# A change to a kernel

A Trainium2 kernel in Tile for eight cores. Each change is traced through the code before it is run; then its result is given, and at the end why.

## The inputs

From the reference program:

~~~python
kernel_name = 'mk_macaron_d1_jaxref_r8_d07b52'
~~~

The reference program's inputs, by name, type and shape, before any split over the cores:

~~~text
L0_attn_x: bfloat16 [4, 1024, 128]
L0_attn_w_qkv: bfloat16 [128, 384]
L0_attn_w_proj: bfloat16 [128, 128]
L0_ffn_router_w: bfloat16 [128, 14]
L0_ffn_rms_w: bfloat16 [14, 128]
L0_ffn_w1: bfloat16 [14, 128, 256]
L0_ffn_w2: bfloat16 [14, 256, 128]
L0_ffn_rms_w_s: bfloat16 [2, 128]
L0_ffn_w1_s: bfloat16 [2, 128, 256]
L0_ffn_w2_s: bfloat16 [2, 256, 128]
~~~

## The kernel

This version passes the check below.

~~~python
import math
import ml_dtypes
import numpy as np
import concourse.bass as bass
from concourse import mybir
from concourse.libnrt import PhysicalAddress, get_dma_mask_from_physical, logical_to_physical_core_id
F32 = mybir.dt.float32
BF16 = mybir.dt.bfloat16
U32 = mybir.dt.uint32
ACT = mybir.ActivationFunctionType
ALU = mybir.AluOpType
AX = mybir.AxisListType
EPS = 1e-5
RMS_EPS = 1.1920929e-07
GATE_EPS = 1e-9
NODE = 128
CHIP = 8
H, DH = 16, 8
FAR = -1024.0
EXP_RANGE = 82.0
SHIFT = -3.0
SCALE = DH ** -0.5
def input_shard_spec():
    return {"L0_attn_x": (("core_a", "core_b"), None, None)}
def _bf(a):
    return np.asarray(a, np.float32).astype(ml_dtypes.bfloat16)
def _split3(v):
    v = np.asarray(v, np.float64)
    hi = _bf(v).astype(np.float64)
    mid = _bf(v - hi).astype(np.float64)
    lo = _bf(v - hi - mid).astype(np.float64)
    return hi, mid, lo
def _tables():
    plain = np.array([2.0 ** (-0.5 * (i + 1)) for i in range(H)])
    hi, mid, lo = _split3(plain / SCALE)
    kc = np.zeros((2, 128, 8, 2, 64), np.float32)
    qc = np.zeros((2, 128, 512), np.float32)
    mk = np.zeros((2, 128, 64), np.float32)
    sc = np.zeros((128, 8), np.float32)
    tk = np.zeros((2, 1024), np.float32)
    tq = np.zeros((2, 128, 4), np.float32)
    u = np.arange(512)
    for par in range(2):
        tok_own = 2 * u + par
        tok_peer = 2 * u + 1 - par
        for r in range(4):
            for s, tok in enumerate((tok_own, tok_peer)):
                t2 = tok.reshape(8, 64)
                for j in range(3):
                    kc[par, 32 * r + 8 + j, :, s, :] = 8 * (t2 // 8)
                    kc[par, 32 * r + 11 + j, :, s, :] = t2 % 8
                for j in range(16):
                    kc[par, 32 * r + 16 + j, :, s, :] = (t2 % 128) // 8 == j
            qc[par, 32 * r + 14] = 8 * (tok_own // 8) + 4
            qc[par, 32 * r + 15] = 1
            for j in range(16):
                qc[par, 32 * r + 16 + j] = np.where(j > (tok_own % 128) // 8, FAR, 0.0)
        w = np.arange(64)
        ktok = np.concatenate([2 * w + par, 2 * w + 1 - par])
        qtok = 2 * w + par
        mk[par] = (ktok[:, None] <= qtok[None, :])
        tk[par] = np.stack([tok_own.reshape(8, 64), tok_peer.reshape(8, 64)], 1).reshape(-1)
        tq[par] = tok_own.reshape(4, 128).T
    for g in range(4):
        for r in range(4):
            h = 4 * g + r
            for j in range(2):
                sc[32 * r + 8 + 3 * j, g] = hi[h]
                sc[32 * r + 9 + 3 * j, g] = mid[h]
                sc[32 * r + 10 + 3 * j, g] = lo[h]
            sc[32 * r + 14, 4 + g] = -hi[h]
            sc[32 * r + 15, 4 + g] = SHIFT / SCALE
    kc = kc.reshape(2, 128, 1024)
    lim = ((EXP_RANGE - 6.0 * plain) / (SCALE * 128 * 1.03)) ** 2
    gt = np.zeros((128, 130), np.float32)
    gt[:, 0:128] = np.kron(np.eye(16), np.ones((8, 8)))
    gt[:, 128] = np.repeat(lim ** 8, 8)
    gt[:, 129] = 1.0
    return kc, qc, mk, sc, tk, tq, gt, plain
def kernel(tc, ins, outs):
    nc = tc.nc
    x_in = ins["L0_attn_x"]
    out = outs[0]
    kc_np, qc_np, mk_np, sc_np, tk_np, tq_np, gt_np, slopes = _tables()
    kc_d = nc.inline_tensor(_bf(kc_np), name="kc_tab")
    qc_d = nc.inline_tensor(_bf(qc_np), name="qc_tab")
    mk_d = nc.inline_tensor(_bf(mk_np), name="mk_tab")
    idf_d = nc.inline_tensor(np.eye(128, dtype=np.float32), name="idf_tab")
    idb_d = nc.inline_tensor(_bf(np.eye(128)), name="idb_tab")
    sc_d = nc.inline_tensor(sc_np, name="sc_tab")
    tk_d = nc.inline_tensor(tk_np, name="tk_tab")
    tq_d = nc.inline_tensor(tq_np, name="tq_tab")
    gt_d = nc.inline_tensor(gt_np, name="gt_tab")
    misc_np = np.zeros((128, 24), np.float32)
    misc_np[:, 0:14] = np.arange(14)[None, :]
    misc_np[:, 16:20] = -0.5
    misc_d = nc.inline_tensor(misc_np, name="misc_tab")
    par = nc.sync.partition_id() % 2
    with (
        tc.sbuf_pool(name="const", bufs=1) as cp,
        tc.sbuf_pool(name="big", bufs=1) as bp,
        tc.sbuf_pool(name="work", bufs=2) as wp,
        tc.sbuf_pool(name="abuf", bufs=14) as ap_,
        tc.sbuf_pool(name="gbuf", bufs=4) as gp_,
        tc.sbuf_pool(name="pbuf", bufs=10) as pp_,
        tc.psum_pool(name="ps", bufs=1) as ps,
    ):
        class Bank:
            def __init__(self, tag, offset, bufs):
                self.kw = dict(tag=tag, offset=offset, bufs=bufs)
            def tile(self, shape, dtype, name):
                return ps.tile(shape, dtype, name=name, **self.kw)
        pz = Bank("z", 0, 2)
        pS = Bank("S", 0, 3)
        pye = Bank("ye", 8192, 2)
        pacc = Bank("acc", 12288, 1)
        pm = Bank("m", 14336, 1)
        tl = cp.tile([128, 8], F32, name="tl")
        nc.vector.memset(tl[:], 0.0)
        nc.scalar.activation(tl[:], tl[:], ACT.Silu)
        warm = cp.tile([128, 512], BF16, name="warm")
        nc.vector.memset(warm[:], 0.0)
        vaug = bp.tile([128, 8, 16, 32], BF16, name="vaug")
        nc.gpsimd.memset(vaug[:], 1.0)
        obuf = bp.tile([128, 4, 4, 2, 128], BF16, name="obuf")
        nc.vector.memset(obuf[:], 0.0)
        xt = bp.tile([128, 4, 128], BF16, name="xt")
        xv = x_in[0].rearrange("(t p two) d -> two p t d", two=2, p=128)
        nc.sync.dma_start(xt[:], xv[bass.ds(par, 1)].squeeze(0))
        rms_b = cp.tile([16, 128], BF16, name="rms_b")
        nc.scalar.dma_start(rms_b[0:2, :], ins["L0_ffn_rms_w_s"][:])
        nc.scalar.dma_start(rms_b[2:16, :], ins["L0_ffn_rms_w"][:])
        idb = cp.tile([128, 128], BF16, name="idb")
        nc.scalar.dma_start(idb[:], idb_d[:])
        misc = cp.tile([128, 24], F32, name="misc")
        nc.sync.dma_start(misc[:], misc_d[:])
        w1 = bp.tile([128, 16, 256], BF16, name="w1")
        w2 = bp.tile([128, 16, 2, 128], BF16, name="w2")
        nc.scalar.dma_start(w1[:, 0:2], ins["L0_ffn_w1_s"][:].rearrange("e d f -> d e f"))
        nc.sync.dma_start(w1[:, 2:6], ins["L0_ffn_w1"][0:4].rearrange("e d f -> d e f"))
        idf = cp.tile([128, 128], F32, name="idf")
        nc.scalar.dma_start(idf[:], idf_d[:])
        rw_b = cp.tile([128, 14], BF16, name="rw_b")
        nc.scalar.dma_start(rw_b[:], ins["L0_ffn_router_w"][:])
        for a, b in ((4, 10), (10, 14)):
            nc.sync.dma_start(w1[:, 2 + a:2 + b], ins["L0_ffn_w1"][a:b].rearrange("e d f -> d e f"))
        nc.scalar.dma_start(w2[:, 0:2], ins["L0_ffn_w2_s"][:].rearrange("e (p c) d -> p e c d", c=2))
        for a, b in ((0, 4), (4, 10), (10, 14)):
            nc.sync.dma_start(w2[:, 2 + a:2 + b], ins["L0_ffn_w2"][a:b].rearrange("e (p c) d -> p e c d", c=2))
        wqkv = bp.tile([128, 3, 4, 4, 8], BF16, name="wqkv")
        nc.sync.dma_start(wqkv[:], ins["L0_attn_w_qkv"][:].rearrange("d (t g r k) -> d t g r k", t=3, g=4, r=4))
        qc = bp.tile([128, 512], BF16, name="qc")
        nc.sync.dma_start(qc[:], qc_d[:][bass.ds(par, 1)].squeeze(0))
        kc = bp.tile([128, 2, 512], BF16, name="kc")
        nc.sync.dma_start(kc[:], kc_d[:].rearrange("two p (s n) -> two p s n", s=2)[bass.ds(par, 1)].squeeze(0))
        sc = cp.tile([128, 8], F32, name="sc")
        nc.sync.dma_start(sc[:], sc_d[:])
        gtab = cp.tile([128, 130], F32, name="gtab")
        nc.sync.dma_start(gtab[:], gt_d[:])
        mk = cp.tile([128, 64], BF16, name="mk")
        nc.sync.dma_start(mk[:], mk_d[:][bass.ds(par, 1)].squeeze(0))
        wpj = bp.tile([128, 128], BF16, name="wpj")
        nc.sync.dma_start(wpj[:], ins["L0_attn_w_proj"][:])
        def warmup(n):
            for _ in range(n):
                wz = pz.tile([128, 2, 512], F32, name="wz")
                nc.tensor.matmul(wz[:, 0], warm[:, 0:128], warm[:], start=True, stop=True)
        rmsT = cp.tile([128, 16], F32, name="rmsT")
        w1s = bp.tile([128, 16, 256], BF16, name="w1s")
        wqa = bp.tile([128, 2, 4, 4, 32], BF16, name="wqa")
        hown = bp.tile([128, 2, 256], BF16, name="hown")
        hpeer = bp.tile([128, 2, 256], BF16, name="hpeer")
        kaug = bp.tile([128, 4, 2, 512], BF16, name="kaug")
        qaug = bp.tile([128, 4, 512], BF16, name="qaug")
        x1 = bp.tile([128, 4, 128], F32, name="x1")
        x2 = bp.tile([128, 4, 128], F32, name="x2")
        def prep_w1(e, eng):
            eng.tensor_scalar(w1s[:, e], w1[:, e], rmsT[:, e:e + 1], None, ALU.mult)
        def ln_stats(src, n):
            mv = wp.tile([128, n, 2], F32, name="mv%d" % n)
            st = wp.tile([128, n, 6], F32, name="st%d" % n)
            for t in range(n):
                nc.vector.bn_stats(st[:, t], src[:, t])
            for t in range(n):
                nc.vector.bn_aggr(mv[:, t], st[:, t])
            return mv
        class Pre:
            pass
        def g_norm(p, src, n):
            mv = ln_stats(src, n)
            ab = wp.tile([128, 2, n], F32, name="ab%d" % n)
            nc.vector.tensor_scalar(ab[:, 1], mv[:, :, 1], 1.0 + RMS_EPS, RMS_EPS * EPS, ALU.mult, ALU.add)
            pw = wp.tile([128, 2, n], F32, name="pw%d" % n)
            nc.gpsimd.tensor_tensor(pw[:, 1], ab[:, 1], misc[:, 16:16 + n], ALU.pow)
            nc.vector.tensor_scalar(ab[:, 0], mv[:, :, 1], EPS, None, ALU.add)
            nc.gpsimd.tensor_tensor(pw[:, 0], ab[:, 0], misc[:, 16:16 + n], ALU.pow)
            yield
            xs = wp.tile([128, n, 128], F32, name="xs%d" % n)
            for t in range(n):
                nc.vector.tensor_scalar(xs[:, t], src[:, t], mv[:, t, 0:1], pw[:, 1, t:t + 1], ALU.subtract, ALU.mult)
            yield
            tp = pm.tile([128, n, 128], F32, name="tp%d" % n)
            for t in range(n):
                nc.tensor.transpose(tp[:, t], xs[:, t], idf[:])
                if n == 4:
                    warmup(1)
            if n == 4:
                warmup(2)
            h16 = wp.tile([128, 128 * n], BF16, name="h16_%d" % n)
            p.h16 = [h16[:, 256 * i:256 * i + 256] for i in range(n // 2)]
            tpf = tp[:].rearrange("p t n -> p (t n)")
            for i in range(n // 2):
                nc.vector.tensor_copy(p.h16[i], tpf[:, 256 * i:256 * i + 256])
            p.n = n
            p.hi = h16
            p.lo = wp.tile([128, 128 * n], BF16, name="lo%d" % n)
            nc.vector.tensor_tensor(p.lo[:], tpf, h16[:], ALU.subtract)
            p.ir = wp.tile([128, n], F32, name="ir%d" % n)
            nc.vector.tensor_tensor(p.ir[:], pw[:, 0], ab[:, 1], ALU.mult)
            nc.vector.tensor_tensor(p.ir[:], p.ir[:], pw[:, 1], ALU.mult)
        def g_gates(p):
            n = p.n
            W = lambda shape, dt, name: wp.tile(shape, dt, name="%s_%d" % (name, n))
            lp = pm.tile([128, n, 14], F32, name="lp%d" % n)
            for t in range(n):
                nc.tensor.matmul(lp[:, t], p.hi[:, 128 * t:128 * t + 128], rw_b[:], start=True, stop=False)
                nc.tensor.matmul(lp[:, t], p.lo[:, 128 * t:128 * t + 128], rw_b[:], start=False, stop=True)
            lg = W([128, n, 14], F32, "lg")
            nc.vector.tensor_tensor(lg[:], lp[:], p.ir[:].unsqueeze(2).to_broadcast([128, n, 14]), ALU.mult)
            m8 = W([128, n, 8], F32, "m8")
            i8 = W([128, n, 8], U32, "i8")
            for t in range(n):
                nc.vector.max(m8[:, t], lg[:, t])
            ee = W([128, n, 2, 14], F32, "ee")
            d = W([128, n, 14], F32, "d")
            nc.vector.tensor_tensor(d[:], lg[:], m8[:, :, 0:1].to_broadcast([128, n, 14]), ALU.subtract)
            for t in range(n):
                nc.vector.max_index(i8[:, t], m8[:, t], lg[:, t])
            yield
            th = W([128, n, 14], F32, "th")
            nc.scalar.activation(th[:], d[:], ACT.Tanh, scale=0.5)
            idx = W([128, n, 2], F32, "idx")
            nc.vector.tensor_copy(idx[:], i8[:, :, 0:2])
            io = misc[:, 0:14].unsqueeze(1).to_broadcast([128, n, 14])
            o1 = W([128, n, 14], F32, "o1")
            o2 = W([128, n, 14], F32, "o2")
            nc.vector.tensor_tensor(o1[:], io, idx[:, :, 0:1].to_broadcast([128, n, 14]), ALU.is_equal)
            nc.vector.tensor_tensor(o2[:], io, idx[:, :, 1:2].to_broadcast([128, n, 14]), ALU.is_equal)
            yield
            nc.vector.tensor_scalar(th[:], th[:], -1.0, 1.0, ALU.mult, ALU.add)
            nc.vector.tensor_tensor(o1[:], o1[:], o2[:], ALU.add)
            rc = W([128, n, 14], F32, "rc")
            nc.vector.reciprocal(rc[:], th[:])
            nc.vector.tensor_scalar(ee[:, :, 0], rc[:], 2.0, -1.0, ALU.mult, ALU.add)
            nc.vector.tensor_tensor(ee[:, :, 1], ee[:, :, 0], o1[:], ALU.mult)
            yield
            sm = W([128, n, 2], F32, "sm")
            nc.vector.tensor_reduce(sm[:], ee[:], AX.X, ALU.add)
            dn = W([128, n], F32, "dn")
            nc.vector.scalar_tensor_tensor(dn[:], sm[:, :, 0], GATE_EPS, sm[:, :, 1], ALU.mult, ALU.add)
            nc.vector.reciprocal(dn[:], dn[:])
            p.gt = W([128, n, 16], F32, "gt")
            nc.vector.memset(p.gt[:, :, 0:2], 0.5)
            nc.vector.scalar_tensor_tensor(p.gt[:, :, 2:16], ee[:, :, 1], 0.5, dn[:].unsqueeze(2).to_broadcast([128, n, 14]), ALU.mult, ALU.mult)
        def run(*gens):
            for g in gens:
                for _ in g:
                    pass
        def u_z(k, h16):
            z = pz.tile([128, 2, 2, 256], F32, name="z")
            for e in range(2):
                for c in range(2):
                    nc.tensor.matmul(z[:, e, c], w1s[:, 2 * k + e, c::2], h16, start=True, stop=True)
            a = ap_.tile([128, 2, 2, 256], BF16, name="a")
            nc.scalar.activation(a[:], z[:], ACT.Silu)
            return a
        def u_ye(k, a):
            ye = pye.tile([128, 2, 2, 128], F32, name="ye")
            for t in range(2):
                for e in range(2):
                    for c in range(2):
                        nc.tensor.matmul(
                            ye[:, t, e], a[:, e, c, 128 * t:128 * t + 128], w2[:, 2 * k + e, c],
                            start=(t == 0 and e == 0 and c == 0), stop=(c == 1), skip_group_check=True,
                        )
            return ye
        class Ffn:
            def __init__(self, s, y, xin, dst, pooled):
                self.s, self.y, self.xin, self.dst, self.pooled = s, y, xin, dst, pooled
                self.late = []
                self.first = s == 0
                self.c = xin if not pooled else None
                self.acc = None
            def prod(self, k, ye, gt):
                gv = gt[:, :, 2 * k:2 * k + 2].unsqueeze(3).to_broadcast([128, 2, 2, 128])
                if k in self.pooled:
                    pr = gp_.tile([128, 2, 2, 128], F32, name="prf")
                    nc.vector.tensor_tensor(pr[:], ye[:], gv, ALU.mult)
                    if self.acc is None:
                        self.acc = pr
                    else:
                        nc.gpsimd.tensor_tensor(self.acc[:], self.acc[:], pr[:], ALU.add)
                    if k == self.pooled[-1]:
                        self.c = wp.tile([128, 2, 128], F32, name="cpool")
                        nc.gpsimd.tensor_tensor(self.c[:], self.acc[:, :, 0], self.xin, ALU.add)
                        nc.gpsimd.tensor_tensor(self.c[:], self.c[:], self.acc[:, :, 1], ALU.add)
                else:
                    pr = gp_.tile([128, 2, 2, 128], BF16, name="prb")
                    nc.vector.tensor_tensor(pr[:], ye[:], gv, ALU.mult)
                    self.late.append((k, pr))
            def accum(self):
                for k, pr in self.late:
                    for e in range(2):
                        nc.tensor.matmul(self.y, idb[:], pr[:, :, e], start=self.first, stop=(k == 7 and e == 1), skip_group_check=True)
                        self.first = False
                self.late = []
            def fold(self):
                self.accum()
                nc.vector.tensor_tensor(self.dst, self.y, self.c if not self.pooled else self.c[:], ALU.add)
        def g_attn_h(s):
            mv = ln_stats(x1[:, 2 * s:2 * s + 2], 2)
            va = wp.tile([128, 2], F32, name="va")
            nc.vector.tensor_scalar(va[:], mv[:, :, 1], EPS, None, ALU.add)
            rs = wp.tile([128, 2], F32, name="rs")
            nc.gpsimd.tensor_tensor(rs[:], va[:], misc[:, 16:18], ALU.pow)
            yield
            hn = wp.tile([128, 2, 128], BF16, name="hn")
            for t in range(2):
                nc.vector.tensor_scalar(hn[:, t], x1[:, 2 * s + t], mv[:, t, 0:1], rs[:, t:t + 1], ALU.subtract, ALU.mult)
            yield
            tp = pm.tile([128, 256], BF16, name="tpb")
            for t in range(2):
                nc.tensor.transpose(tp[:, 128 * t:128 * t + 128], hn[:, t], idb[:])
            nc.vector.tensor_copy(hown[:, s], tp[:])
        def phys(logical):
            return logical_to_physical_core_id(logical, 0, trn_type="TRN2")
        def engines(src, dst, n, skip=0):
            free = get_dma_mask_from_physical(src, dst)
            got = [e for e in range(16) if free >> e & 1][skip:skip + n]
            assert len(got) == n, (src, dst, free)
            return sum(1 << e for e in got)
        def send_peer(cc, s):
            for arm in tc.SwitchCoreId([mybir.EngineType.Pool], n=NODE):
                me = arm.pa.phys
                base = arm.logical - arm.logical % CHIP
                peer = phys(base + ((arm.logical % CHIP) ^ 1))
                pa = PhysicalAddress.from_phys(peer)
                cc.remote_dma(
                    hpeer[:, s], hown[:, s], remote_sem=cc.sems[s], pid=pa.pnc, routing_id=pa.rid,
                    dma_engine_mask=engines(me, peer, 8),
                )
            cc.wait_inc(cc.sems[s], 8, acquire=[hpeer[:, s]])
        def send_root(cc, s, fin):
            for arm in tc.SwitchCoreId([mybir.EngineType.Pool], n=NODE):
                me = arm.pa.phys
                rank = arm.logical % CHIP
                root = phys(arm.logical - rank)
                pa = PhysicalAddress.from_phys(root)
                for t in range(2):
                    cc.remote_dma(
                        obuf[:, 2 * s + t, rank // 2, rank % 2], fin[:, t], remote_sem=cc.sems[2 + s], pid=pa.pnc, routing_id=pa.rid,
                        dma_engine_mask=engines(me, root, 4, 4 * t),
                    )
                if rank == 0:
                    cc.wait_inc(cc.sems[2 + s], 64, acquire=[obuf[:, 2 * s:2 * s + 2]])
        def ho(s):
            return hown[:, s].rearrange("p (a n) -> p a n", a=4)
        def hp(s):
            return hpeer[:, s].rearrange("p (a n) -> p a n", a=4)
        def do_q(s, g):
            qp = pm.tile([128, 256], F32, name="qp")
            nc.tensor.matmul(qp[:], wqa[:, 0, g].rearrange("d r k -> d (r k)"), hown[:, s], start=True, stop=True)
            nc.vector.scalar_tensor_tensor(
                qaug[:, g, 256 * s:256 * s + 256], qp[:], sc[:, g:g + 1], qc[:, 256 * s:256 * s + 256], ALU.add, ALU.add)
        def put_k(kp, s, g, last):
            wk = wqa[:, 1, g].rearrange("d r k -> d (r k)")
            nc.tensor.matmul(kp[:, :, 0], wk, ho(s), start=True, stop=last, skip_group_check=True)
            nc.tensor.matmul(kp[:, :, 1], wk, hp(s), start=False, stop=last, skip_group_check=True)
        def do_k(s, g):
            kp = pm.tile([128, 4, 2, 64], F32, name="kp")
            put_k(kp[:], s, g, True)
            nc.vector.scalar_tensor_tensor(
                kaug[:, g, s], kp[:].rearrange("p a b n -> p (a b n)"), sc[:, 4 + g:5 + g], kc[:, s], ALU.add, ALU.add)
        def do_v(s):
            wv = wqkv[:, 2].rearrange("d g r k -> d (g r k)")
            vp = pm.tile([128, 4, 16, 8], F32, name="vp")
            for i, hx in enumerate((ho(s), hp(s))):
                for b in range(4):
                    nc.tensor.matmul(vp[64 * i:64 * i + 64, b].rearrange("p h k -> p (h k)"), hx[:, b], wv, start=True, stop=True, tile_position=(0, 64 * i))
            nc.vector.tensor_copy(vaug[:, 4 * s:4 * s + 4, :, 0:8].rearrange("p b h k -> p (b h) k"), vp[:].rearrange("p b h k -> p (b h) k"))
        def s_units(s, gs):
            b = 4 * s
            units = []
            for g in gs:
                if s:
                    units.append((512, [(g, 0, 0, 256, 0), (g, 1, 0, 256, 256)], False))
                    units.append((512, [(g, 2, 0, 256, 0), (g, 3, 0, 256, 256)], False))
                units.append((512, [
                    (g, b, 0, 64, 192), (g, b + 1, 64, 64, 128), (g, b + 2, 128, 64, 64), (g, b + 3, 192, 64, 0),
                    (g, b, 64, 192, 256), (g, b + 2, 192, 64, 448)], True))
            units.append((256, [(gs[0], b + 1, 128, 128, 0), (gs[1], b + 1, 128, 128, 128)], False))
            return units
        def pv_pieces(pieces, masked):
            if not masked:
                return pieces
            g, kb, q0, w, o = pieces[0]
            return [(g, kb, 0, 256, o)] + pieces[1:4] + pieces[5:]
        def attention(done):
            units = []
            for s in range(2):
                for gs in ((0, 1), (2, 3)):
                    us = s_units(s, gs)
                    for n, u in enumerate(us):
                        units.append((s, gs, n, len(us), u))
            accs = {}
            seen = set()
            pend = []
            def pv(item):
                s, gs, n, tot, (wid, pieces, masked), P = item
                if (s, gs[0]) not in accs:
                    pair = pacc.tile([128, 2, 256], F32, name="acc")
                    for n2, g in enumerate(gs):
                        accs[(s, g)] = pair[:, n2]
                for g, kb, q0, w, o in pv_pieces(pieces, masked):
                    for r in range(4):
                        nc.tensor.matmul(
                            accs[(s, g)][32 * r:32 * r + 32, q0:q0 + w], vaug[:, kb, 4 * g + r], P[r // 2][:, r % 2, o:o + w],
                            start=(s, gs, r) not in seen, stop=(n == tot - 1),
                            tile_position=(0, 32 * r), skip_group_check=True,
                        )
                        seen.add((s, gs, r))
                if n == tot - 1:
                    for g in gs:
                        ab = wp.tile([128, 256], BF16, name="accs%d" % g)
                        nc.vector.tensor_copy(ab[:], accs[(s, g)])
                        done[(s, g)] = ab
            for i, (s, gs, n, tot, u) in enumerate(units):
                wid, pieces, masked = u
                S = [pS.tile([128, 2, 512], F32, name="S") for _ in range(2)]
                for g, kb, q0, w, o in pieces:
                    for r in range(4):
                        nr = 32 if q0 + 256 * s == 64 * kb else 16
                        kr = kaug[32 * r:32 * r + nr, g, kb // 4, 128 * (kb % 4):128 * (kb % 4) + 128]
                        nc.tensor.matmul(
                            S[r // 2][:, r % 2, o:o + w], kr, qaug[32 * r:32 * r + nr, g, 256 * s + q0:256 * s + q0 + w],
                            start=True, stop=True, tile_position=(32 * r, 0),
                        )
                P = [pp_.tile([128, 2, 512], BF16, name="P") for _ in range(2)]
                for j in range(2):
                    nc.scalar.activation(P[j][:, :, 0:wid], S[j][:, :, 0:wid], ACT.Exp, scale=SCALE)
                    yield 2 * i + j
                    if masked:
                        v = P[j][:, :, 0:256].rearrange("p i (a n) -> p i a n", a=4)
                        nc.vector.tensor_tensor(v, v, mk[:].unsqueeze(1).unsqueeze(1).to_broadcast([128, 2, 4, 64]), ALU.mult)
                pend.append((s, gs, n, tot, u, P))
                if len(pend) > 2:
                    pv(pend.pop(0))
            while pend:
                pv(pend.pop(0))
                yield -1
        def g_out(s, done):
            tp = pm.tile([128, 2, 16, 32], BF16, name="otp")
            for t in range(2):
                for g in range(4):
                    nc.tensor.transpose(tp[:, t, 4 * g:4 * g + 4].rearrange("p r k -> p (r k)"), done[(s, g)][:, 128 * t:128 * t + 128], idb[:])
            rec = wp.tile([128, 2, 16, 1], F32, name="rec")
            nc.vector.reciprocal(rec[:], tp[:, :, :, 8:9])
            o_ = wp.tile([128, 2, 16, 8], BF16, name="o_")
            nc.vector.tensor_tensor(o_[:], tp[:, :, :, 0:8], rec[:].to_broadcast([128, 2, 16, 8]), ALU.mult)
            os_ = [o_[:, 0], o_[:, 1]]
            yield
            tq = pm.tile([128, 2, 128], BF16, name="tq")
            for t in range(2):
                nc.tensor.transpose(tq[:, t], os_[t].rearrange("p h k -> p (h k)"), idb[:])
            oT = wp.tile([128, 2, 128], BF16, name="oT")
            nc.vector.tensor_copy(oT[:], tq[:])
            yield
            pp = pm.tile([128, 2, 128], F32, name="pp")
            for t in range(2):
                nc.tensor.matmul(pp[:, t], oT[:, t], wpj[:], start=True, stop=True)
            nc.vector.tensor_tensor(x2[:, 2 * s:2 * s + 2], pp[:], x1[:, 2 * s:2 * s + 2], ALU.add)
            yield
        flag = cp.tile([1, 1], mybir.dt.int32, name="flag")
        def g_guard():
            wq = wqkv[:, 0].rearrange("d g r k -> d (g r k)")
            wk = wqkv[:, 1].rearrange("d g r k -> d (g r k)")
            blk = gtab[:, 0:128]
            wv = wqkv[:, 2].rearrange("d g r k -> d (g r k)")
            pg = pm.tile([128, 3, 128], F32, name="pg")
            for j, w in enumerate((wq, wk, wv)):
                nc.tensor.matmul(pg[:, j], w, w, start=True, stop=True)
            gram = wp.tile([128, 3, 128], F32, name="gram")
            nc.vector.tensor_tensor(gram[:], pg[:], blk.unsqueeze(1).to_broadcast([128, 3, 128]), ALU.mult)
            yield
            gb = wp.tile([128, 2, 128], BF16, name="gb")
            nc.vector.tensor_scalar(gb[:], gram[:, 0:2], 16.0, -16.0, ALU.min, ALU.max)
            top = wp.tile([128, 1], F32, name="top")
            nc.vector.tensor_reduce(top[:], gram[:].rearrange("p a b -> p (a b)"), AX.X, ALU.max, apply_absolute_value=True)
            yield
            cur = (gb[:, 1], gb[:, 0])
            for lvl in range(3):
                pa = pm.tile([128, 2, 128], F32, name="pa")
                if lvl == 0:
                    nc.tensor.matmul(pa[:, 0], gb[:, 0], gb[:, 1], start=True, stop=True)
                    nc.tensor.matmul(pa[:, 1], gb[:, 1], gb[:, 0], start=True, stop=True)
                else:
                    nc.tensor.matmul(pa[:, 0], cur[:, 1], cur[:, 0], start=True, stop=True)
                    nc.tensor.matmul(pa[:, 1], cur[:, 0], cur[:, 1], start=True, stop=True)
                cur = wp.tile([128, 2, 128], BF16 if lvl < 2 else F32, name="gp%d" % lvl)
                nc.vector.tensor_copy(cur[:], pa[:])
                yield
            pr = wp.tile([128, 128], F32, name="gpr")
            nc.vector.tensor_tensor(pr[:], cur[:, 0], cur[:, 1], ALU.mult)
            rs_ = wp.tile([128, 1], F32, name="grs")
            nc.vector.tensor_reduce(rs_[:], pr[:], AX.X, ALU.add)
            yield
            ph = pm.tile([128, 1], F32, name="ph")
            nc.tensor.matmul(ph[:], blk, rs_[:], start=True, stop=True)
            b1 = wp.tile([128, 1], F32, name="gb1")
            nc.vector.tensor_scalar(b1[:], ph[:], gtab[:, 128:129], None, ALU.is_gt)
            bad = wp.tile([128, 1], F32, name="gbad")
            nc.vector.scalar_tensor_tensor(bad[:], top[:], 16.0, b1[:], ALU.is_ge, ALU.add)
            yield
            pf = pm.tile([1, 1], F32, name="pf")
            nc.tensor.matmul(pf[:], bad[:], gtab[:, 129:130], start=True, stop=True)
            nc.vector.tensor_copy(flag[:], pf[:])
        def slow_attention():
            tkb = bp.tile([128, 1024], F32, name="tkb")
            nc.sync.dma_start(tkb[:], tk_d[:][bass.ds(par, 1)].squeeze(0).partition_broadcast(128))
            tqb = bp.tile([128, 4], F32, name="tqb")
            nc.sync.dma_start(tqb[:], tq_d[:][bass.ds(par, 1)].squeeze(0))
            far = bp.tile([128, 4, 1024], BF16, name="far")
            for t in range(4):
                nc.vector.tensor_scalar(far[:, t], tkb[:], tqb[:, t:t + 1], -1e30, ALU.is_gt, ALU.mult)
            for s in range(2):
                do_v(s)
            osl = bp.tile([128, 4, 16, 8], BF16, name="osl")
            for g in range(4):
                qf = bp.tile([128, 512], F32, name="qf")
                kf = bp.tile([128, 2, 512], F32, name="kf")
                for s in range(2):
                    qp = pm.tile([128, 256], F32, name="qp")
                    nc.tensor.matmul(qp[:], wqa[:, 0, g].rearrange("d r k -> d (r k)"), hown[:, s], start=True, stop=True)
                    nc.vector.tensor_copy(qf[:, 256 * s:256 * s + 256], qp[:])
                    kp = pm.tile([128, 4, 2, 64], F32, name="kp")
                    put_k(kp[:], s, g, True)
                    nc.vector.tensor_copy(kf[:, s], kp[:].rearrange("p a b n -> p (a b n)"))
                for r in range(4):
                    h = 4 * g + r
                    for t in range(4):
                        nk = 256 * (t + 1)
                        S = pS.tile([128, 2, 512], F32, name="S")
                        for c in range(0, nk, 512):
                            w = min(512, nk - c)
                            nc.tensor.matmul(
                                S[:, c // 512, 0:w], qf[32 * r:32 * r + 8, 128 * t:128 * t + 128], kf[32 * r:32 * r + 8, c // 512, 0:w],
                                start=True, stop=True, tile_position=(32 * r, 0))
                        fb = wp.tile([128, 1024], F32, name="fb")
                        nc.vector.scalar_tensor_tensor(fb[:, 0:nk], tkb[:, 0:nk], float(slopes[h]), far[:, t, 0:nk], ALU.mult, ALU.add)
                        nc.vector.scalar_tensor_tensor(
                            fb[:, 0:nk], S[:].rearrange("p a b -> p (a b)")[:, 0:nk], SCALE, fb[:, 0:nk], ALU.mult, ALU.add)
                        nm = wp.tile([128, 1], F32, name="nm")
                        nc.vector.tensor_reduce(nm[:], fb[:, 0:nk], AX.X, ALU.max, negate=True)
                        pf_ = wp.tile([128, 1024], BF16, name="pfb")
                        nc.scalar.activation(pf_[:, 0:nk], fb[:, 0:nk], ACT.Exp, bias=nm[:])
                        acc = pacc.tile([128, 32], F32, name="acc")
                        for kb in range(2 * t + 2):
                            pt = pm.tile([128, 128], BF16, name="pt")
                            nc.tensor.transpose(pt[:], pf_[:, 128 * kb:128 * kb + 128], idb[:])
                            pts = wp.tile([128, 128], BF16, name="pts")
                            nc.vector.tensor_copy(pts[:], pt[:])
                            nc.tensor.matmul(acc[:], pts[:], vaug[:, kb, h], start=(kb == 0), stop=(kb == 2 * t + 1))
                        rc_ = wp.tile([128, 1], F32, name="rcs")
                        nc.vector.reciprocal(rc_[:], acc[:, 8:9])
                        nc.vector.tensor_scalar(osl[:, t, h], acc[:, 0:8], rc_[:], None, ALU.mult)
            for t in range(4):
                tq_ = pm.tile([128, 128], BF16, name="tq")
                nc.tensor.transpose(tq_[:], osl[:, t].rearrange("p h k -> p (h k)"), idb[:])
                oT = wp.tile([128, 128], BF16, name="oTs")
                nc.vector.tensor_copy(oT[:], tq_[:])
                pp = pm.tile([128, 128], F32, name="pp")
                nc.tensor.matmul(pp[:], oT[:], wpj[:], start=True, stop=True)
                nc.vector.tensor_tensor(x2[:, t], pp[:], x1[:, t], ALU.add)
        def chain(*gens):
            for g in gens:
                yield from g
        ov = out[:].rearrange("b (t p q) d -> p t b (q d)", t=4, q=2)
        ENG = {mybir.EngineType.Activation, mybir.EngineType.PE, mybir.EngineType.DVE, mybir.EngineType.Pool}
        with tc.collective(
            replica_groups=[list(range(8))], shared_outs=[hpeer[:], obuf[:]], sems=4,
        ) as cc:
            p = Pre()
            seq = [(s, k) for s in range(2) for k in range(8)]
            with tc.manual_schedule(engines=ENG):
                warmup(8)
                rmp = pm.tile([128, 16], BF16, name="rmp")
                nc.tensor.transpose(rmp[:], rms_b[:], idb[0:16, 0:16])
                warmup(5)
                nc.vector.tensor_copy(rmsT[:], rmp[:])
                for e in range(4):
                    nc.scalar.activation(w1s[:, e], w1[:, e], ACT.Copy, scale=rmsT[:, e:e + 1])
                nn = g_norm(p, xt, 4)
                next(nn)
                warmup(6)
                prep_w1(4, nc.vector)
                prep_w1(5, nc.vector)
                run(nn)
                a = []
                def z_next():
                    s, k = seq[len(a)]
                    a.append(u_z(k, p.h16[s]))
                z_next()
                gg = g_gates(p)
                next(gg)
                z_next()
                prep_w1(6, nc.vector)
                prep_w1(7, nc.vector)
                for e in range(8, 16):
                    prep_w1(e, nc.gpsimd)
                nc.gpsimd.memset(wqa[:], 0.0)
                for t in range(2):
                    nc.gpsimd.tensor_copy(wqa[:, t, :, :, 0:8], wqkv[:, t])
                z_next()
                run(gg)
                for _ in range(4):
                    z_next()
                ye = {}
                yt = pacc.tile([128, 2, 2, 128], F32, name="y")
                F = [Ffn(s, yt[:, s], xt[:, 2 * s:2 * s + 2], x1[:, 2 * s:2 * s + 2], (1, 2, 3)) for s in range(2)]
                def do_ye(n):
                    ye[n] = u_ye(seq[n][1], a[n])
                upto = (8, 9, 9, 10, 10, 11, 11, 12, 13, 14, 15, 16)
                def step(n):
                    if n + 1 < 16 and n + 1 not in ye:
                        do_ye(n + 1)
                    s, k = seq[n]
                    F[s].accum()
                    F[s].prod(k, ye[n], p.gt[:, 2 * s:2 * s + 2])
                    while len(a) < (upto[n] if n < 12 else 16):
                        z_next()
                        if len(a) == 16:
                            nc.scalar.activation(tl[:], a[15][:, 0, 0, 0:8], ACT.Exp)
                    if n >= 3:
                        next(guard, None)
                do_ye(0)
                guard = g_guard()
                for n in range(9):
                    step(n)
                F[0].fold()
                hA = g_attn_h(0)
                next(hA)
                step(9)
                next(hA)
                step(10)
                run(hA)
            send_peer(cc, 0)
            with tc.manual_schedule(engines=ENG):
                step(11)
                do_q(0, 0)
                do_q(0, 1)
                step(12)
                step(13)
                do_k(0, 0)
                step(14)
                do_k(0, 1)
                step(15)
                run(guard)
                F[1].fold()
            fin = [wp.tile([128, 2, 128], BF16, name="fin") for _ in range(2)]
            def ffn2(P2, a2, f):
                ys = []
                def f_z():
                    s, k = seq[len(a2)]
                    a2.append(u_z(k, P2[s].h16[0]))
                yt2 = pacc.tile([128, 2, 2, 128], F32, name="y")
                F2 = [Ffn(s, yt2[:, s], x2[:, 2 * s:2 * s + 2], fin[s][:], (1, 2, 3)) for s in range(2)]
                def f_ye(n):
                    ys.append((n, u_ye(seq[n][1], a2[n])))
                def f_prod():
                    n, ye_ = ys.pop(0)
                    s, k = seq[n]
                    F2[s].accum()
                    F2[s].prod(k, ye_, P2[s].gt)
                    if k == 7:
                        F2[s].fold()
                for n in range(16):
                    next(f, None)
                    if n + 2 == 8:
                        for _ in range(3):
                            next(f, None)
                    while len(a2) < min(16, n + 3):
                        f_z()
                    f_ye(n)
                    if len(ys) > 1:
                        f_prod()
                f_prod()
            def fast():
                p0, p1 = Pre(), Pre()
                done = {}
                a2 = []
                att = attention(done)
                with tc.manual_schedule(engines=ENG):
                    hB = g_attn_h(1)
                    for i in att:
                        next(hB, None)
                        if i < 2:
                            (do_q, do_k)[i](0, 2)
                        if i == 2:
                            break
                send_peer(cc, 1)
                with tc.manual_schedule(engines=ENG):
                    f = None
                    for i in att:
                        if i == 3:
                            do_v(0)
                        elif i == 5:
                            do_q(0, 3)
                        elif i == 6:
                            do_k(0, 3)
                        elif i in QH:
                            do_q(1, QH.index(i))
                        elif i == VH:
                            do_v(1)
                        elif i in KH:
                            do_k(1, KH.index(i))
                        if i == 18:
                            f = chain(g_out(0, done), g_norm(p0, x2[:, 0:2], 2), g_gates(p0))
                        elif i < 0:
                            if not a2:
                                nc.scalar.activation(tl[:], tl[:], ACT.Silu)
                            run(f)
                            s, k = seq[len(a2)]
                            a2.append(u_z(k, p0.h16[0]))
                        if f:
                            next(f, None)
                    f = chain(g_out(1, done), g_norm(p1, x2[:, 2:4], 2), g_gates(p1))
                    ffn2((p0, p1), a2, f)
            def slow():
                run(g_attn_h(1))
                send_peer(cc, 1)
                slow_attention()
                p0, p1 = Pre(), Pre()
                run(g_norm(p0, x2[:, 0:2], 2), g_gates(p0))
                run(g_norm(p1, x2[:, 2:4], 2), g_gates(p1))
                ffn2((p0, p1), [], iter(()))
            QH = (8, 10, 22, 24)
            VH = 14
            KH = (12, 16, 26, 28)
            unsafe = nc.values_load(flag[0:1, 0:1], min_val=0, max_val=256)
            with tc.If(unsafe == 0, preferred_fallthrough_block=True) as arms:
                fast()
            with arms.Else():
                slow()
            for s in range(2):
                send_root(cc, s, fin[s])
                for t in range(2 * s, 2 * s + 2):
                    nc.sync.dma_start(ov[:, t], obuf[:, t].rearrange("p b q d -> p b (q d)"))
~~~

## The check

Each version is built for the chip and then run in the instruction-level simulator with its race detector on. The run must end, and the outputs must be finite and agree with the reference within bounds. A version can fail by a data race, a semaphore race, a deadlock, NaN or inf, wrong values, a read of memory that it has not written, or a refusal by the build. The simulator fills memory that was never written with NaN and refuses most reads of bytes that still belong to an earlier tile. Tile gives a tile its slot at its first write; tiles of one tag take their slots in the order in which the code first writes them, while other ready work may be reordered; a deadlock over slots is found when the kernel is built.

## Change 1, to the kernel above

~~~diff
--- before.py
+++ after.py
@@ -311,7 +311,7 @@
             def accum(self):
                 for k, pr in self.late:
                     for e in range(2):
-                        nc.tensor.matmul(self.y, idb[:], pr[:, :, e], start=self.first, stop=(k == 7 and e == 1), skip_group_check=True)
+                        nc.tensor.matmul(self.y, idb[:], pr[:, :, e], start=self.first, stop=True, skip_group_check=True)
                         self.first = False
                 self.late = []
             def fold(self):
@@ -489,15 +489,12 @@
             pg = pm.tile([128, 3, 128], F32, name="pg")
             for j, w in enumerate((wq, wk, wv)):
                 nc.tensor.matmul(pg[:, j], w, w, start=True, stop=True)
-            gram = wp.tile([128, 3, 128], F32, name="gram")
-            nc.vector.tensor_tensor(gram[:], pg[:], blk.unsqueeze(1).to_broadcast([128, 3, 128]), ALU.mult)
-            yield
-            gb = wp.tile([128, 2, 128], BF16, name="gb")
-            nc.vector.tensor_scalar(gb[:], gram[:, 0:2], 16.0, -16.0, ALU.min, ALU.max)
+            gb = wp.tile([128, 3, 128], BF16, name="gb")
+            nc.vector.tensor_tensor(gb[:], pg[:], blk.unsqueeze(1).to_broadcast([128, 3, 128]), ALU.mult)
+            yield
             top = wp.tile([128, 1], F32, name="top")
-            nc.vector.tensor_reduce(top[:], gram[:].rearrange("p a b -> p (a b)"), AX.X, ALU.max, apply_absolute_value=True)
-            yield
-            cur = (gb[:, 1], gb[:, 0])
+            nc.vector.tensor_reduce(top[:], gb[:].rearrange("p a b -> p (a b)"), AX.X, ALU.max, apply_absolute_value=True)
+            cur = None
             for lvl in range(3):
                 pa = pm.tile([128, 2, 128], F32, name="pa")
                 if lvl == 0:
@@ -507,7 +504,7 @@
                     nc.tensor.matmul(pa[:, 0], cur[:, 1], cur[:, 0], start=True, stop=True)
                     nc.tensor.matmul(pa[:, 1], cur[:, 0], cur[:, 1], start=True, stop=True)
                 cur = wp.tile([128, 2, 128], BF16 if lvl < 2 else F32, name="gp%d" % lvl)
-                nc.vector.tensor_copy(cur[:], pa[:])
+                nc.scalar.copy(cur[:], pa[:])
                 yield
             pr = wp.tile([128, 128], F32, name="gpr")
             nc.vector.tensor_tensor(pr[:], cur[:, 0], cur[:, 1], ALU.mult)
@@ -629,9 +626,10 @@
                 F = [Ffn(s, yt[:, s], xt[:, 2 * s:2 * s + 2], x1[:, 2 * s:2 * s + 2], (1, 2, 3)) for s in range(2)]
                 def do_ye(n):
                     ye[n] = u_ye(seq[n][1], a[n])
+                LATE = (6, 7)
                 upto = (8, 9, 9, 10, 10, 11, 11, 12, 13, 14, 15, 16)
                 def step(n):
-                    if n + 1 < 16 and n + 1 not in ye:
+                    if n + 1 < 8 + LATE[0] and n + 1 not in ye:
                         do_ye(n + 1)
                     s, k = seq[n]
                     F[s].accum()
@@ -640,7 +638,7 @@
                         z_next()
                         if len(a) == 16:
                             nc.scalar.activation(tl[:], a[15][:, 0, 0, 0:8], ACT.Exp)
-                    if n >= 3:
+                    if 2 <= n <= 7 or n in (11, 12):
                         next(guard, None)
                 do_ye(0)
                 guard = g_guard()
@@ -657,14 +655,11 @@
             with tc.manual_schedule(engines=ENG):
                 step(11)
                 do_q(0, 0)
+                step(12)
+                run(guard)
                 do_q(0, 1)
-                step(12)
                 step(13)
                 do_k(0, 0)
-                step(14)
-                do_k(0, 1)
-                step(15)
-                run(guard)
                 F[1].fold()
             fin = [wp.tile([128, 2, 128], BF16, name="fin") for _ in range(2)]
             def ffn2(P2, a2, f):
@@ -694,24 +689,43 @@
                     if len(ys) > 1:
                         f_prod()
                 f_prod()
+            def late_ffn():
+                y = pacc.tile([128, 2, 128], F32, name="yl")
+                G = Ffn(0, y[:], x1[:, 2:4], x1[:, 2:4], ())
+                for k in LATE:
+                    G.prod(k, u_ye(k, a[8 + k]), p.gt[:, 2:4])
+                    if k == LATE[-1]:
+                        G.fold()
+                    else:
+                        G.accum()
+                    yield
             def fast():
                 p0, p1 = Pre(), Pre()
                 done = {}
                 a2 = []
                 att = attention(done)
                 with tc.manual_schedule(engines=ENG):
-                    hB = g_attn_h(1)
                     for i in att:
-                        next(hB, None)
-                        if i < 2:
-                            (do_q, do_k)[i](0, 2)
+                        if i == 0:
+                            L = late_ffn()
+                            next(L)
+                            do_k(0, 1)
+                        if i == 1:
+                            run(L)
+                            hB = g_attn_h(1)
+                            next(hB)
+                            do_q(0, 2)
+                        if i > 1:
+                            next(hB, None)
                         if i == 2:
+                            do_k(0, 2)
+                        if i == 3:
                             break
                 send_peer(cc, 1)
                 with tc.manual_schedule(engines=ENG):
                     f = None
                     for i in att:
-                        if i == 3:
+                        if i == 4:
                             do_v(0)
                         elif i == 5:
                             do_q(0, 3)
@@ -736,6 +750,8 @@
                     f = chain(g_out(1, done), g_norm(p1, x2[:, 2:4], 2), g_gates(p1))
                     ffn2((p0, p1), a2, f)
             def slow():
+                L = late_ffn()
+                run(L)
                 run(g_attn_h(1))
                 send_peer(cc, 1)
                 slow_attention()
~~~

### Trace

1. The diff, hunk by hunk.
 - `accum`: `stop=True` on every matmul into `y` (tag acc, byte 12288).
 - `g_guard`: `gram` goes; `gb` becomes [128,3,128] BF16, written straight from `pg`, without the clip. `top` reduces `gb`.
 - Guard levels: `nc.scalar.copy` from `pa` (tag m) replaces the Vector copy.
 - `LATE = (6, 7)`; `do_ye` is limited to n+1 < 14; guard calls move.
 - Second scheduled block: steps 14, 15 and `do_k(0, 1)` go; `run(guard)` moves.
 - `late_ffn`: new PSUM tile `yl` (tag acc), uses `a[14]`, `a[15]`, tag ye.
 - `fast`: late work at i = 0 and 1, shifted q/k/hB, break at 3, `do_v(0)` at 4.
 - `slow`: runs `late_ffn` first.

2. Does `stop=True` end the sum? The start flag is still `self.first`, true only for F[0]'s first matmul. The Trainium skill (PSUM) states that `last_mm` behaves as plain 0x0 and that a matmul without `first_mm` adds where the bit is set and overwrites where it is clear. F[0]'s start clears the bank; F[1], with first False, finds clear columns 256..511 and overwrites them, then adds. Nothing restarts the group, and F[1] now ends at k=5, which the old stop condition would never have marked.

3. Guard operands. `tensor_tensor` takes PSUM `pg` and SBUF `blk`: one PSUM input, BF16 SBUF output, legal. `top` is F32 from a max, so no low-precision sum arises. `cur = None` is not read at lvl 0, which uses `gb[:, 0]` and `gb[:, 1]`. Can the missing clip change the branch? Entries of magnitude 16 or more still give `top >= 16`, hence `bad` at least 1, even if the eighth-power sum is large. Below 16 the clip never acted. Only enormous weights could overflow along the way; Gram entries near 128 give about 1.6e4, 3e8, 7e16 and a product near 5e33, still finite. ScalarE may read PSUM and write SBUF, and Copy is in every table set.

4. Guard trips. The calls at n=2..7 are six: (pg, gb), (top, lvl 0), (lvl 1), (lvl 2), (pr, rs_), (ph, b1, bad). The seventh, at n=11, does `pf` and `flag`; n=12 and `run(guard)` find it exhausted. Between the sixth and seventh the m bank serves `tpb`; `ph` has been read by `b1` already, so no m tile is held over. `flag` is written before `values_load`.

5. FFN indices. At n=12, 13 < 14 issues ye 13; at n=13, 14 < 14 is false. So ye 0..13 are all made, and step 13 finds `ye[13]`. `upto[11]` = 16 makes all sixteen `a` tiles by step 11. F[1] pools k=1,2,3 (c set at k=3) and accumulates 0, 4, 5; `fold` takes in 5 and writes x1[:, 2:4]. Missing are k=6 and 7, exactly `a[14]` and `a[15]`.

6. `late_ffn`. `Ffn(0, ...)` makes first True, and `pooled=()` makes c the AP x1[:, 2:4]; `self.pooled[-1]` lies behind `k in self.pooled`, so it is not evaluated. Gates are `p.gt[:, 2:4]`, the right token half. k=6: e=0 starts, e=1 adds. k=7 adds twice, then `fold` does x1 = yl + x1 elementwise with dst equal to one input, same addresses. `yl` takes 1024 bytes of the acc bank after F[1]'s fold has read `yt`; the attention's `acc` tile first writes after i=5, long after yl's read.

7. Overlapped PSUM. S has three 4096-byte slots from 0; the third, 8192..12288, covers both ye slots. Can late ye and S wait on each other? At i=0 unit 0 has written two S tiles, slots 0 and 1, bytes 0..8191. ye for k=6 takes 8192 upward, where ye 13 has been consumed by step 13. At i=1 ye for k=7 follows. Unit 1's first S, slot 2, comes after both `prod` reads in issue order. PE order is S, ye6, accum6, kp, ye7, accum7, qp, S; DVE's matching reads never need a later PE instruction. No cycle.

8. Attention feeds. Unit 0 needs g=0: q and k from the block before. Unit 1 (i=2,3) needs g=1: `do_q(0, 1)` earlier, `do_k(0, 1)` at i=0. Unit 3 (i=6,7) needs g=2: q at 1, k at 2. Unit 4 (i=8,9) needs g=3: q at 5, k at 6. The first `pv` runs after i=5 and `do_v(0)` is at 4. The second half's QH, KH and VH positions are untouched; breaking at 3 resumes at 4, so no index is skipped.

9. hB: its first `next` at i=1 follows `run(L)`, so statistics see the finished x1. i=2 writes `hn`; i=3 writes `hown[:, 1]` before the break and `send_peer(cc, 1)`. In `slow`, `run(L)` also precedes `g_attn_h(1)`, and `slow_attention` makes its own q, k and v. x2 later reads the completed x1.

10. Slots of `a`, 14 of them: `a[14]` and `a[15]` sit in slots 0 and 1 and are now read inside both arms. a2's first twelve tiles can take slots 2..13, dead by then. A thirteenth wants a slot again; in `fast` the late reads come well before it, and earlier a2 tiles are consumed too. Could the `Else` arm's reads delay the release seen in `fast`? The printed lines do not show how releases across arms are counted, and the Trainium skill does not say. This remains a residual risk, not a finding. `prb` with four slots and two uses has room.

11. Weighing: no certain fault appears. The riskiest new access is late ye in bytes shared with S slot 2, closed by unit 0 occupying only slots 0 and 1 and by both `prod` reads preceding unit 1. The next is the cross-arm hold of `a[14]`/`a[15]`. The forecast is a pass.

Verdict before the run: it passes the check (chance of passing: 77 in 100).

### Result

The version passed the check.

## Why change 1 passed

A near version deadlocked:

~~~text
concourse.bass_interp.DeadlockException: Deadlock detected!
Tile acc_1120 (needed by I-1121, InstMatmult from kernel.py::426) is waiting for a slot of tag 'acc' (without tag= or offset=, a tile's tag is its name) of pool 'ps' (bufs=1); all of that tag's slots are held by y_379.
If the tiles on a line above must be live at the same time, raise bufs= for their tag or give some of them another tag.
If tiles on the same bytes must be live at the same time, give one of them other bytes, for example with offset= or a larger ring window.
Core 0, ins I-1122, InstMatmult from kernel.py::426 deadlocked waiting for instruction I-1121, InstMatmult from kernel.py::426 to start in instruction I-1122
[cut]
~~~

From that version to this one (the hunks that bear on the fault; 2 others are left out):

~~~diff
--- before.py
+++ after.py
@@ -660,4 +661,5 @@
                 step(13)
                 do_k(0, 0)
+                F[1].fold()
             fin = [wp.tile([128, 2, 128], BF16, name="fin") for _ in range(2)]
             def ffn2(P2, a2, f):
@@ -688,4 +690,14 @@
                         f_prod()
                 f_prod()
+            def late_ffn():
+                y = pacc.tile([128, 2, 128], F32, name="yl")
+                G = Ffn(0, y[:], x1[:, 2:4], x1[:, 2:4], ())
+                for k in LATE:
+                    G.prod(k, u_ye(k, a[8 + k]), p.gt[:, 2:4])
+                    if k == LATE[-1]:
+                        G.fold()
+                    else:
+                        G.accum()
+                    yield
             def fast():
                 p0, p1 = Pre(), Pre()
@@ -696,9 +708,9 @@
                     for i in att:
                         if i == 0:
-                            step(14)
+                            L = late_ffn()
+                            next(L)
                             do_k(0, 1)
                         if i == 1:
-                            step(15)
-                            F[1].fold()
+                            run(L)
                             hB = g_attn_h(1)
                             next(hB)
@@ -739,7 +751,6 @@
                     ffn2((p0, p1), a2, f)
             def slow():
-                step(14)
-                step(15)
-                F[1].fold()
+                L = late_ffn()
+                run(L)
                 run(g_attn_h(1))
                 send_peer(cc, 1)
~~~

The change could most easily have broken at the one-slot tag `acc` across the two arms. A tile frees its slot only after all its accessors, and those in `slow` count even while the `fast` arm is being scheduled. This rule comes from how slots are released; the message agrees with it.

In the near version `step(14)`, `step(15)` and `F[1].fold()` stood in both arms, all using `yt`. The message names `y_379` as holder and `acc_1120` as waiter. The message gives no arm, but counting lines from the hunk headers puts `kernel.py::426` at the matmul in `pv`, and only `fast` calls `attention`. There `acc` would need `y` freed, while `y`'s last reads were issued later, in `slow`.

In this version `F[1].fold()` precedes the `If`, so `y` has no accessor in either arm. Each arm then makes its own `pacc.tile(..., name="yl")`, and `G.fold()` is that tile's last reader inside the same arm, before attention writes `acc`.

`a[14]` and `a[15]` are still read in both arms. That is harmless: their tag has 14 slots, and 12 remain for `a2`, whose earlier tiles are freed as `u_ye` consumes them.

On a chip. No chip run of this version is shown, and a pass in the simulator leaves that open.

The trace in hindsight. The forecast was right. Steps 5 and 6 placed `F[1]`'s fold before the branch and `yl` inside it, but never asked who still holds `y` across the arms, which is what decides the case.

Step 3 is false: "Gram entries near 128 give about 1.6e4, 3e8, 7e16 and a product near 5e33, still finite" leaves out the eight-term sums. With all 64 entries of a block at 128, the levels are about 1.3e5, 1.4e11 and 1.5e23, and the product, about 2e46, overflows fp32. Such weights were not run.

Step 10 left open the cross-arm hold of `a[14]` and `a[15]`; the result settles that it builds.

To carry over. When work moves into both arms of an `If`, list each tile made before the branch and touched in the second arm. Its slot, if the tile was first written before the branch, stays held through the first arm, so a one-slot tag reused there deadlocks.
